# A change to a kernel

A Trainium2 kernel in raw Bass. Each change is traced through the code before it is run; then its result is given, and at the end why.

## The kernel

This version passes the check below.

~~~python
from contextlib import ExitStack
import concourse.bass as bass
from concourse import mybir
ALU = mybir.AluOpType
ACT = mybir.ActivationFunctionType
F32 = mybir.dt.float32
BF16 = mybir.dt.bfloat16
AX_X = mybir.AxisListType.X
P = 128
def xattn_moe_kernel(nc, x, ctx_in, wq, bq, wk, bk, wv, bv, wo, bo, router_w, router_b, expert_w, expert_b, out):
    B, SQ, DM = x.shape
    _, SK, DC = ctx_in.shape
    NE = router_w.shape[1]
    HEADS = 16
    DH = DM // HEADS
    C = DM // P
    HC = P // DH
    T = SQ // P
    NT = B * T
    CC = 2
    DCC = DC // CC
    HB = B // 2
    EPS = 1e-5
    SCALE = DH ** -0.5
    assert DM == 256 and SQ == 256 and T == 2 and C == 2 and B % 2 == 0
    x_v = x.rearrange("b (p i) d -> b p i d", i=T)
    out_v = out.rearrange("b (p i) d -> b p i d", i=T)
    with ExitStack() as ctx:
        def sb(name, shape, dt=F32):
            return ctx.enter_context(nc.sbuf_tensor(name, shape, dt))
        def sem(name):
            return ctx.enter_context(nc.semaphore(name))
        bank = [ctx.enter_context(nc.psum_tensor(f"bank{i}", [P, 512], F32)) for i in range(2)]
        s_ps = ctx.enter_context(nc.psum_tensor("s_ps", [P, 4, 512], F32))
        pv_ps = [ctx.enter_context(nc.psum_tensor(f"pv{i}", [P, 512], F32)) for i in range(2)]
        ident = sb("ident", [P, P])
        identb = sb("identb", [P, P], BF16)
        headmask = sb("headmask", [P, HC])
        sel = sb("sel", [P, HEADS, SK], BF16)
        onespair = sb("onespair", [P, 2, 32])
        iota_e = sb("iota_e", [P, NE])
        eps_half = sb("eps_half", [P, 2])
        wq_sb = sb("wq_sb", [P, C, DM])
        wk_sb = sb("wk_sb", [DCC, CC, DM])
        wv_sb = sb("wv_sb", [DCC, CC, DM])
        wo_sb = sb("wo_sb", [P, C, DM])
        wr_sb = sb("wr_sb", [P, C, NE])
        we_sb = sb("we_sb", [P, C, NE, DM])
        bq_sb = sb("bq_sb", [P, C])
        bq_s = sb("bq_s", [P, C])
        bk_sb = sb("bk_sb", [P, C])
        bv_sb = sb("bv_sb", [SK, DM])
        bo_sb = sb("bo_sb", [P, DM])
        br_sb = sb("br_sb", [P, NE])
        be_sb = sb("be_sb", [P, NE, DM])
        ctx_sb = sb("ctx_sb", [SK, B, DC])
        ctxT = sb("ctxT", [DCC, CC, B * SK])
        kT = sb("kT", [P, C, B * SK])
        kbd = sb("kbd", [P, C, B, HC, SK])
        vpad = sb("vpad", [P, B, HEADS, 32])
        x_sb = sb("x_sb", [P, B, T, DM])
        stats = sb("stats", [P, B, T, 6])
        mv = sb("mv", [P, B, T, 2])
        rstd = sb("rstd", [P, B, T])
        xn = sb("xn", [P, 2, T, DM])
        xnT = sb("xnT", [P, 2, C, SQ])
        qT = sb("qT", [P, C, B * SQ])
        smax = sb("smax", [P, 2, T, HEADS])
        nmax = sb("nmax", [P, 2, T, 2 * HEADS], BF16)
        nmaxT = sb("nmaxT", [P, 2, SQ], BF16)
        probs = sb("probs", [P, 4, 4, SQ])
        rden = sb("rden", [P, 2, SQ])
        attnT = sb("attnT", [P, 2, C, SQ])
        stats2 = sb("stats2", [P, B, T, 6])
        mv2 = sb("mv2", [P, B, T, 2])
        rstd2 = sb("rstd2", [P, B, T])
        xn2T = sb("xn2T", [P, C, B * SQ])
        lg = sb("lg", [P, NT, NE])
        lgm = sb("lgm", [P, NT, NE])
        elg = sb("elg", [P, NT, NE])
        lmx = sb("lmx", [P, NT])
        idx = sb("idx", [P, NT])
        cand = sb("cand", [P, NT, NE])
        gate = sb("gate", [P, NT])
        ohg = sb("ohg", [P, NT, NE])
        names = ("ones ident_z const wk wv wq bkq bv ctx wo bo router we be sem_bqs "
                 "ctxT ctxT_sb kT kT_sb kbd xT xT_sb q q_sb v v_sb vpad_z probs_z nmaxT_z "
                 "bn mv rstd xn xbo "
                 "mx smax nmh nml nmT nmT_sb st exp pv rdenp attn wo_ps x2 bn2 mv2 rstd2 xn2 x2T x2T_sb "
                 "lg_ps lg rt elg ffn acc ymine out").split()
        S = {n: sem("s_" + n) for n in names}
        s_x = [sem(f"s_xload{b}") for b in range(B)]
        def jobs_of(b):
            mx = [("mx", b + 1, k) for k in range(T * HEADS // 4)] + [("nm", b + 1, 0)] if b + 1 < B else []
            done = b >= 1
            groups = [mx[0:3], mx[3:6] + [("wo", b - 1, 0)] * done, mx[6:8] + [("x2T", b - 1, 0)] * done,
                      mx[8:9] + [("lg", b - 1, 0)] * done]
            return groups
        sched = [[("mx", 0, k) for k in range(T * HEADS // 4)] + [("nm", 0, 0)]]
        for b in range(B):
            sched += jobs_of(b)
        sched.append([("wo", B - 1, 0), ("x2T", B - 1, 0), ("lg", B - 1, 0)])
        def freed_by(job):
            kind, b, k = job
            return {"mx": (S["smax"], 8 * b + k + 1), "nm": (S["nmT_sb"], b + 1), "wo": (S["x2"], b + 1),
                    "x2T": (S["x2T_sb"], b + 1), "lg": (S["lg"], b + 1)}[kind]
        flat = [j for g in sched for j in g]
        slot_of = {j: n % 2 for n, j in enumerate(flat)}
        before = {j: (flat[n - 2] if n >= 2 else None) for n, j in enumerate(flat)}
        block = ctx.enter_context(nc.Block())
        @block.sync
        def _(sp):
            for b in range(B):
                sp.dma_start(x_sb[:, b, :, :], x_v[b]).then_inc(s_x[b], 16)
                if b == 1:
                    sp.dma_start(wq_sb[:], wq.rearrange("(c p) n -> p c n", p=P)).then_inc(S["wq"], 16)
            sp.dma_start(wo_sb[:], wo.rearrange("(c p) n -> p c n", p=P)).then_inc(S["wo"], 16)
            sp.dma_start(bo_sb[:], bo.unsqueeze(0).broadcast_to([P, DM])).then_inc(S["bo"], 16)
            sp.dma_start(wr_sb[:], router_w.rearrange("(c p) n -> p c n", p=P)).then_inc(S["router"], 16)
            sp.dma_start(br_sb[:], router_b.unsqueeze(0).broadcast_to([P, NE])).then_inc(S["router"], 16)
            for c in range(C):
                sp.dma_start(we_sb[:, c], expert_w[:, c * P:(c + 1) * P, :].rearrange("e p n -> p e n")).then_inc(S["we"], 16)
            sp.dma_start(be_sb[:].rearrange("p e n -> p (e n)"),
                         expert_b.rearrange("e n -> (e n)").unsqueeze(0).broadcast_to([P, NE * DM])).then_inc(S["be"], 16)
            for t in range(NT):
                sp.wait_ge(S["acc"], (2 * NE + 0) * (t + 1))
                if t % T == T - 1:
                    sp.dma_start(out_v[t // T], x_sb[:, t // T, :, :]).then_inc(S["out"], 16)
            sp.wait_ge(S["out"], 16 * B)
        @block.gpsimd
        def _(pool):
            g = nc.gpsimd
            g.memset(ident[:], 0.0).then_inc(S["ident_z"], 1)
            g.memset(identb[:], 0.0).then_inc(S["ident_z"], 1)
            g.memset(sel[:], 0.0).then_inc(S["ident_z"], 1)
            g.memset(headmask[:], 1.0).then_inc(S["ident_z"], 1)
            g.memset(onespair[:], 0.0).then_inc(S["ident_z"], 1)
            g.memset(eps_half[:], -0.5).then_inc(S["ident_z"], 1)
            g.iota(iota_e[:], pattern=[[1, NE]], base=0, channel_multiplier=0,
                   allow_small_or_imprecise_dtypes=True).then_inc(S["ident_z"], 1)
            pool.wait_ge(S["ident_z"], 7)
            for m in (ident, identb):
                g.affine_select(out=m[:], in_=m[:], compare_op=ALU.not_equal, fill=1.0, base=0,
                                pattern=[[-1, P]], channel_multiplier=1).then_inc(S["const"], 1)
            for par in range(2):
                g.memset(onespair[:, par, 16 * par:16 * par + 16], 1.0).then_inc(S["const"], 1)
            g.memset(vpad[:], 0.0).then_inc(S["vpad_z"], 1)
            g.affine_select(out=headmask[:], in_=headmask[:], compare_op=ALU.is_ge, fill=0.0, base=0,
                            pattern=[[-DH, HC]], channel_multiplier=1).then_inc(S["const"], 1)
            pool.wait_ge(S["const"], 5)
            g.affine_select(out=headmask[:], in_=headmask[:], compare_op=ALU.is_ge, fill=0.0, base=DH - 1,
                            pattern=[[DH, HC]], channel_multiplier=-1).then_inc(S["const"], 1)
            for half in range(2):
                pool.wait_ge(S["const"], 6 + half)
                g.affine_select(out=sel[:], in_=sel[:], compare_op=ALU.not_equal, fill=1.0, base=-HEADS * half,
                                pattern=[[-1, HEADS], [0, SK]], channel_multiplier=1).then_inc(S["const"], 1)
            g.memset(nmaxT[:], 0.0).then_inc(S["nmaxT_z"], 1)
            def inv_std(b, mv_, rstd_, ready, done):
                pool.wait_ge(S[ready], b + 1)
                g.tensor_tensor(rstd_[:, b, :], mv_[:, b, :, 1], eps_half[:, 0:T], ALU.pow).then_inc(S[done], 1)
            pool.wait_ge(S["const"], 8)
            for b in range(B):
                inv_std(b, mv, rstd, "mv", "rstd")
                pool.wait_ge(S["kT_sb"], 2 * (b // HB + 1))
                for c in range(C):
                    k_b = kT[:, c, b * SK:(b + 1) * SK]
                    g.tensor_tensor(kbd[:, c, b], k_b.unsqueeze(1).broadcast_to([P, HC, SK]),
                                    headmask[:].unsqueeze(2).broadcast_to([P, HC, SK]), ALU.mult).then_inc(S["kbd"], 1)
            for b in range(B):
                pool.wait_ge(S["xn"], T * (b + 1))
                if b == 0:
                    pool.wait_ge(S["bo"], 16)
                g.tensor_tensor(x_sb[:, b], x_sb[:, b], bo_sb[:].unsqueeze(1).broadcast_to([P, T, DM]),
                                ALU.add).then_inc(S["xbo"], 1)
            for b in range(B):
                inv_std(b, mv2, rstd2, "mv2", "rstd2")
        @block.scalar
        def _(act):
            a = nc.scalar
            act.dma_start(ctx_sb[:], ctx_in.rearrange("b s d -> s b d")).then_inc(S["ctx"], 16)
            act.dma_start(wk_sb[:], wk.rearrange("(c p) n -> p c n", p=DCC)).then_inc(S["wk"], 16)
            act.dma_start(bk_sb[:], bk.rearrange("(c p) -> p c", p=P), allow_slow_non_contiguous=True).then_inc(S["bkq"], 16)
            act.dma_start(bq_sb[:], bq.rearrange("(c p) -> p c", p=P), allow_slow_non_contiguous=True).then_inc(S["bkq"], 16)
            act.dma_start(wv_sb[:], wv.rearrange("(c p) n -> p c n", p=DCC)).then_inc(S["wv"], 16)
            act.dma_start(bv_sb[:], bv.unsqueeze(0).broadcast_to([SK, DM])).then_inc(S["bv"], 16)
            act.wait_ge(S["bkq"], 32)
            a.mul(bq_s[:], bq_sb[:], SCALE).then_inc(S["sem_bqs"], 1)
            act.wait_ge(S["sem_bqs"], 1)
            for n in range(4):
                c, half = n // 2, n % 2
                act.wait_ge(S["ctxT"], n + 1)
                a.copy(ctxT[:, c, half * HB * SK:(half + 1) * HB * SK],
                       s_ps[0:DCC, n, 0:HB * SK]).then_inc(S["ctxT_sb"], 1)
            kbanks = [bank[0], bank[1], pv_ps[0], pv_ps[1]]
            for n in range(4):
                half, m = n // 2, n % 2
                act.wait_ge(S["kT"], n + 1)
                a.activation(kT[:, m, half * HB * SK:(half + 1) * HB * SK], kbanks[n][:, 0:HB * SK], ACT.Identity,
                             bias=bk_sb[:, m:m + 1]).then_inc(S["kT_sb"], 1)
            for b in range(B):
                act.wait_ge(S["xT"], b + 1)
                if b >= 2:
                    act.wait_ge(S["q"], b - 1)
                a.copy(xnT[:, b % 2].rearrange("p c s -> p (c s)"), bank[b % 2][:]).then_inc(S["xT_sb"], 1)
                act.wait_ge(S["q"], b + 1)
                for m in range(C):
                    a.activation(qT[:, m, b * SQ:(b + 1) * SQ], s_ps[:, b % 2, m * SQ:(m + 1) * SQ], ACT.Identity,
                                 bias=bq_s[:, m:m + 1], scale=SCALE).then_inc(S["q_sb"], 1)
            def copy_nmaxT(b):
                act.wait_ge(S["nmT"], b + 1)
                if b == 0:
                    act.wait_ge(S["nmaxT_z"], 1)
                if b >= 2:
                    act.wait_ge(S["st"], 4 * (b - 1))
                src = bank[slot_of[("nm", b, 0)]][0:2 * HEADS, 0:P].bitcast(BF16)
                a.copy(nmaxT[0:2 * HEADS, b % 2, :], src).then_inc(S["nmT_sb"], 1)
            def copy_x2T(b):
                act.wait_ge(S["x2T"], b + 1)
                a.copy(xn2T[:, :, b * SQ:(b + 1) * SQ],
                       bank[slot_of[("x2T", b, 0)]][:].rearrange("p (c s) -> p c s", c=C)).then_inc(S["x2T_sb"], 1)
            copy_nmaxT(0)
            act.wait_ge(S["probs_z"], 1)
            for b in range(B):
                for q in range(4):
                    n = 4 * b + q
                    act.wait_ge(S["st"], n + 1)
                    if n >= 4:
                        act.wait_ge(S["pv"], (n - 4) // 2 + 1)
                    a.activation(probs[0:SK, n % 4].rearrange("p (a j) s -> p a (j s)", a=2),
                                 s_ps[0:SK, 2 * (n % 2):2 * (n % 2) + 2, :], ACT.Exp).then_inc(S["exp"], 1)
                    if q == 2 and b >= 1:
                        copy_x2T(b - 1)
                if b + 1 < B:
                    copy_nmaxT(b + 1)
            copy_x2T(B - 1)
            act.wait_ge(S["rt"], 2)
            a.activation(elg[:], lgm[:], ACT.Exp).then_inc(S["elg"], 1)
        @block.vector
        def _(dve):
            v = nc.vector
            def layer_norm(b, src, stats_, mv_, rstd_, names_, first):
                bn_, mv_n, rstd_n, xn_n = names_
                for i in range(T):
                    v.bn_stats(stats_[:, b, i, :], src[:, b, i, :]).then_inc(S[bn_], 1)
                for i in range(T):
                    dve.wait_ge(S[bn_], T * b + i + 1)
                    last = v.bn_aggr(mv_[:, b, i, :], stats_[:, b, i, :])
                    last.then_inc(S[bn_ + "a"], 1)
                dve.wait_ge(S[bn_ + "a"], T * (b + 1))
                v.tensor_scalar(mv_[:, b, :, 1], mv_[:, b, :, 1], EPS, None, ALU.add).then_inc(S[mv_n], 1)
            def normalise(b, src, mv_, rstd_, rstd_n, xn_n):
                dve.wait_ge(S[rstd_n], b + 1)
                for i in range(T):
                    v.tensor_scalar(xn[:, b % 2, i, :], src[:, b, i, :], mv_[:, b, i, 0:1], rstd_[:, b, i:i + 1],
                                    ALU.subtract, ALU.mult).then_inc(S[xn_n], 1)
            v.memset(probs[64:P], 0.0).then_inc(S["probs_z"], 1)
            S["bna"], S["bn2a"] = sem("s_bna"), sem("s_bn2a")
            for b in range(B + 1):
                if b < B:
                    dve.wait_ge(s_x[b], 16)
                    layer_norm(b, x_sb, stats, mv, rstd, ("bn", "mv", "rstd", "xn"), True)
                if b >= 1:
                    if b - 1 == 0:
                        dve.wait_ge(S["vpad_z"], 1)
                        dve.wait_ge(S["bv"], 16)
                    else:
                        pass
                if b < B:
                    if b >= 2:
                        dve.wait_ge(S["xT"], b - 1)
                    normalise(b, x_sb, mv, rstd, "rstd", "xn")
                if b >= 1:
                    n = b - 1
                    dve.wait_ge(S["v"], n + 1)
                    for par in range(2):
                        v.tensor_tensor(
                            vpad[0:SK, n].rearrange("p (j r) e -> p j r e", r=2)[:, :, par, 16 * par:16 * par + 16],
                            s_ps[0:SK, 2 + n % 2, 0:DM].rearrange("p (j r e) -> p j r e", r=2, e=DH)[:, :, par, :],
                            bv_sb[:].rearrange("p (j r e) -> p j r e", r=2, e=DH)[:, :, par, :],
                            ALU.add).then_inc(S["v_sb"], 1)
            def max_jobs(b, ks):
                for k in ks:
                    i, grp = k // 4, k % 4
                    dve.wait_ge(S["mx"], 8 * b + k + 1)
                    if b >= 2 and k == 0:
                        dve.wait_ge(S["nml"], b - 1)
                    v.tensor_reduce(smax[:, b % 2, i, 4 * grp:4 * grp + 4],
                                    bank[slot_of[("mx", b, k)]][:, 0:4 * SK].rearrange("p (h k) -> p h k", k=SK),
                                    AX_X, ALU.max).then_inc(S["smax"], 1)
            def neg_max(b):
                dve.wait_ge(S["smax"], 8 * (b + 1))
                if b >= 2:
                    dve.wait_ge(S["nmT"], b - 1)
                v.tensor_scalar(nmax[:, b % 2, :, 0:HEADS], smax[:, b % 2], -1.0, None, ALU.mult).then_inc(S["nmh"], 1)
                dve.wait_ge(S["nmh"], b + 1)
                v.scalar_tensor_tensor(out=nmax[:, b % 2, :, HEADS:2 * HEADS], in0=smax[:, b % 2], scalar=-1.0,
                                       in1=nmax[:, b % 2, :, 0:HEADS], op0=ALU.mult, op1=ALU.subtract).then_inc(S["nml"], 1)
            def divide(b, c):
                n = 2 * b + c
                dve.wait_ge(S["pv"], n + 1)
                if n >= 1:
                    dve.wait_ge(S["attn"], n)
                v.reciprocal(rden[:, c], pv_ps[c][:, SQ:2 * SQ]).then_inc(S["rdenp"], 1)
                dve.wait_ge(S["rdenp"], n + 1)
                if b >= 2:
                    dve.wait_ge(S["wo_ps"], b - 1)
                v.tensor_tensor(attnT[:, b % 2, c], pv_ps[c][:, 0:SQ], rden[:, c], ALU.mult).then_inc(S["attn"], 1)
            def residual(b):
                dve.wait_ge(S["wo_ps"], b + 1)
                dve.wait_ge(S["xbo"], b + 1)
                v.tensor_tensor(x_sb[:, b], bank[slot_of[("wo", b, 0)]][:].rearrange("p (i d) -> p i d", i=T),
                                x_sb[:, b], ALU.add).then_inc(S["x2"], 1)
                dve.wait_ge(S["x2"], b + 1)
                layer_norm(b, x_sb, stats2, mv2, rstd2, ("bn2", "mv2", "rstd2", "xn2"), False)
            def norm2(b):
                if b >= 2:
                    dve.wait_ge(S["x2T"], b - 1)
                normalise(b, x_sb, mv2, rstd2, "rstd2", "xn2")
            def logits(b):
                dve.wait_ge(S["lg_ps"], b + 1)
                v.tensor_tensor(lg[:, T * b:T * b + T],
                                bank[slot_of[("lg", b, 0)]][:, 0:T * NE].rearrange("p (i e) -> p i e", i=T),
                                br_sb[:].unsqueeze(1).broadcast_to([P, T, NE]), ALU.add).then_inc(S["lg"], 1)
            max_jobs(0, range(8))
            neg_max(0)
            dve.wait_ge(S["router"], 32)
            for b in range(B):
                if b >= 1:
                    divide(b - 1, 1)
                if b + 1 < B:
                    max_jobs(b + 1, range(0, 6))
                if b >= 1:
                    residual(b - 1)
                if b + 1 < B:
                    max_jobs(b + 1, range(6, 8))
                    neg_max(b + 1)
                if b >= 1:
                    norm2(b - 1)
                divide(b, 0)
                if b >= 1:
                    logits(b - 1)
            divide(B - 1, 1)
            residual(B - 1)
            norm2(B - 1)
            logits(B - 1)
            dve.wait_ge(S["lg"], B)
            v.tensor_reduce(lmx[:], lg[:], AX_X, ALU.max).then_inc(S["rt"], 1)
            dve.wait_ge(S["rt"], 1)
            v.tensor_tensor(lgm[:], lg[:], lmx[:].unsqueeze(2).broadcast_to([P, NT, NE]), ALU.subtract).then_inc(S["rt"], 1)
            dve.wait_ge(S["rt"], 2)
            v.tensor_scalar(cand[:], lgm[:], 0.0, float(NE), ALU.is_lt, ALU.mult).then_inc(S["rt"], 1)
            dve.wait_ge(S["rt"], 3)
            v.tensor_tensor(cand[:], cand[:], iota_e[:].unsqueeze(1).broadcast_to([P, NT, NE]), ALU.add).then_inc(S["rt"], 1)
            dve.wait_ge(S["rt"], 4)
            v.tensor_reduce(idx[:], cand[:], AX_X, ALU.min).then_inc(S["rt"], 1)
            dve.wait_ge(S["rt"], 5)
            v.tensor_tensor(ohg[:], cand[:], idx[:].unsqueeze(2).broadcast_to([P, NT, NE]), ALU.is_equal).then_inc(S["rt"], 1)
            dve.wait_ge(S["elg"], 1)
            v.tensor_reduce(gate[:], elg[:], AX_X, ALU.add).then_inc(S["rt"], 1)
            dve.wait_ge(S["rt"], 7)
            v.reciprocal(gate[:], gate[:]).then_inc(S["rt"], 1)
            dve.wait_ge(S["rt"], 8)
            v.tensor_tensor(ohg[:], ohg[:], gate[:].unsqueeze(2).broadcast_to([P, NT, NE]), ALU.mult).then_inc(S["rt"], 1)
            dve.wait_ge(S["rt"], 9)
            dve.wait_ge(S["be"], 16)
            n = 0
            for t in range(NT):
                y = x_sb[:, t // T, t % T, :]
                for e in range(NE):
                    if n:
                        dve.wait_ge(S["acc"], n)
                    v.scalar_tensor_tensor(out=y, in0=be_sb[:, e, :], scalar=ohg[:, t, e:e + 1], in1=y,
                                           op0=ALU.mult, op1=ALU.add).then_inc(S["acc"], 1)
                    n += 1
                    g = (NE // 2) * t + e // 2
                    dve.wait_ge(S["ffn"], g + 1)
                    dve.wait_ge(S["acc"], n)
                    v.scalar_tensor_tensor(out=y, in0=s_ps[:, g % 4, (e % 2) * DM:(e % 2 + 1) * DM],
                                           scalar=ohg[:, t, e:e + 1], in1=y,
                                           op0=ALU.mult, op1=ALU.add).then_inc(S["acc"], 1)
                    n += 1
        @block.tensor
        def _(pe):
            m_ = nc.tensor.matmul
            pe.wait_ge(S["const"], 8)
            pe.wait_ge(S["ctx"], 16)
            for n in range(4):
                c, half = n // 2, n % 2
                for b in range(HB):
                    last = nc.tensor.transpose(s_ps[0:DCC, n, b * SK:(b + 1) * SK],
                                               ctx_sb[:, half * HB + b, c * DCC:(c + 1) * DCC], ident[0:SK, 0:SK])
                last.then_inc(S["ctxT"], 1)
            kbanks = [bank[0], bank[1], pv_ps[0], pv_ps[1]]
            pe.wait_ge(S["wk"], 16)
            for n in range(4):
                half, m = n // 2, n % 2
                pe.wait_ge(S["ctxT_sb"], half + 3)
                for c in range(CC):
                    last = m_(kbanks[n][:, 0:HB * SK], wk_sb[:, c, m * P:(m + 1) * P],
                              ctxT[:, c, half * HB * SK:(half + 1) * HB * SK], start=(c == 0), stop=(c == CC - 1))
                last.then_inc(S["kT"], 1)
            pe.wait_ge(S["wv"], 16)
            pe.wait_ge(S["wq"], 16)
            pe.wait_ge(S["ctxT_sb"], 4)
            def values(b):
                if b >= 2:
                    pe.wait_ge(S["v_sb"], 2 * (b - 1))
                for c in range(CC):
                    last = m_(s_ps[0:SK, 2 + b % 2, 0:DM], ctxT[:, c, b * SK:(b + 1) * SK], wv_sb[:, c, :],
                              start=(c == 0), stop=(c == CC - 1))
                last.then_inc(S["v"], 1)
            def x_transposes(b):
                pe.wait_ge(S["xn"], T * (b + 1))
                if b >= 2:
                    pe.wait_ge(S["xT_sb"], b - 1)
                else:
                    pe.wait_ge(S["kT_sb"], b + 1)
                for c in range(C):
                    for i in range(T):
                        last = nc.tensor.transpose(bank[b % 2][:, c * SQ + i * P:c * SQ + (i + 1) * P],
                                                   xn[:, b % 2, i, c * P:(c + 1) * P], ident[:])
                last.then_inc(S["xT"], 1)
            def queries(b):
                pe.wait_ge(S["xT_sb"], b + 1)
                if b >= 2:
                    pe.wait_ge(S["q_sb"], 2 * (b - 1))
                for m in range(C):
                    for c in range(C):
                        last = m_(s_ps[:, b % 2, m * SQ:(m + 1) * SQ], wq_sb[:, c, m * P:(m + 1) * P],
                                  xnT[:, b % 2, c, :], start=(c == 0), stop=(c == C - 1))
                last.then_inc(S["q"], 1)
            for b in range(B):
                x_transposes(b)
                values(b)
                queries(b)
            def job(j):
                kind, b, k = j
                dst = bank[slot_of[j]]
                if before[j] is not None:
                    pe.wait_ge(*freed_by(before[j]))
                if kind == "mx":
                    i, grp = k // 4, k % 4
                    c, h0 = grp // 2, 4 * (grp % 2)
                    pe.wait_ge(S["kbd"], 2 * b + c + 1)
                    m_(dst[:, 0:4 * SK], qT[:, c, b * SQ + i * P:b * SQ + (i + 1) * P],
                       kbd[:, c, b, h0:h0 + 4, :].rearrange("p h k -> p (h k)"), start=True, stop=True).then_inc(S["mx"], 1)
                elif kind == "nm":
                    pe.wait_ge(S["nml"], b + 1)
                    d = dst[0:2 * HEADS, 0:P].bitcast(BF16)
                    for i in range(T):
                        last = nc.tensor.transpose(d[:, i * P:(i + 1) * P], nmax[:, b % 2, i, :], identb[:])
                    last.then_inc(S["nmT"], 1)
                elif kind == "wo":
                    pe.wait_ge(S["attn"], 2 * (b + 1))
                    for i in range(T):
                        for c in range(C):
                            last = m_(dst[:, i * DM:(i + 1) * DM], attnT[:, b % 2, c, i * P:(i + 1) * P], wo_sb[:, c, :],
                                      start=(c == 0), stop=(c == C - 1))
                    last.then_inc(S["wo_ps"], 1)
                elif kind == "x2T":
                    pe.wait_ge(S["xn2"], T * (b + 1))
                    for c in range(C):
                        for i in range(T):
                            last = nc.tensor.transpose(dst[:, c * SQ + i * P:c * SQ + (i + 1) * P],
                                                       xn[:, b % 2, i, c * P:(c + 1) * P], ident[:])
                    last.then_inc(S["x2T"], 1)
                else:
                    pe.wait_ge(S["x2T_sb"], b + 1)
                    for i in range(T):
                        for c in range(C):
                            last = m_(dst[:, i * NE:(i + 1) * NE], xn2T[:, c, b * SQ + i * P:b * SQ + (i + 1) * P],
                                      wr_sb[:, c, :], start=(c == 0), stop=(c == C - 1))
                    last.then_inc(S["lg_ps"], 1)
            def scores(n):
                b, c, par = n // 4, n % 4 // 2, n % 2
                if n >= 2:
                    pe.wait_ge(S["exp"], n - 1)
                for j in range(4):
                    hl = 2 * j + par
                    dst = s_ps[0:SK, 2 * (n % 2) + j // 2, (j % 2) * SQ:(j % 2 + 1) * SQ]
                    m_(dst, kbd[:, c, b, hl, :], qT[:, c, b * SQ:(b + 1) * SQ], start=True, stop=False)
                    last = m_(dst, sel[:, HC * c + hl, :], nmaxT[:, b % 2, :], start=False, stop=True)
                last.then_inc(S["st"], 1)
            def weighted(n):
                b, c, par = n // 4, n % 4 // 2, n % 2
                pe.wait_ge(S["exp"], n + 1)
                if par == 0 and b >= 1:
                    pe.wait_ge(S["attn"], 2 * (b - 1) + c + 1)
                for j in range(4):
                    m_(pv_ps[c][32 * j:32 * j + 32, 0:SQ], vpad[:, b, HC * c + 2 * j + par, :], probs[:, n % 4, j, :],
                       start=(par == 0), stop=(par == 1))
                if par == 1:
                    for r in range(2):
                        for j in range(4):
                            last = m_(pv_ps[c][32 * j:32 * j + 32, SQ:2 * SQ], onespair[:, r, :],
                                      probs[:, (n - 1 + r) % 4, j, :], start=(r == 0), stop=(r == 1))
                    last.then_inc(S["pv"], 1)
            pe.wait_ge(S["q_sb"], 2 * B)
            pe.wait_ge(S["v_sb"], 2 * B)
            for j in sched[0]:
                job(j)
            pe.wait_ge(S["wo"], 16)
            pe.wait_ge(S["router"], 32)
            for n in range(4 * B):
                b = n // 4
                if n % 4 == 0:
                    pe.wait_ge(S["nmT_sb"], b + 1)
                scores(n)
                if n >= 1:
                    weighted(n - 1)
                for j in sched[1 + n]:
                    job(j)
            weighted(4 * B - 1)
            for j in sched[-1]:
                job(j)
            pe.wait_ge(S["we"], 16 * C)
            pe.wait_ge(S["exp"], 4 * B)
            for t in range(NT):
                for e2 in range(NE // 2):
                    g = (NE // 2) * t + e2
                    if g >= 4:
                        pe.wait_ge(S["acc"], 4 * (g - 4) + 4)
                    for c in range(C):
                        last = m_(s_ps[:, g % 4, :], xn2T[:, c, t * P:(t + 1) * P],
                                  we_sb[:, c, 2 * e2:2 * e2 + 2, :].rearrange("p e n -> p (e n)"),
                                  start=(c == 0), stop=(c == C - 1))
                    last.then_inc(S["ffn"], 1)
_INS = ['x', 'ctx_768', 'L0_xattn_Wq', 'L0_xattn_bq', 'L0_xattn_Wk', 'L0_xattn_bk', 'L0_xattn_Wv', 'L0_xattn_bv',
        'L0_xattn_Wo', 'L0_xattn_bo', 'L0_ffn_router_w', 'L0_ffn_router_b', 'L0_ffn_expert_w', 'L0_ffn_expert_b']
_OUTS = [((8, 256, 256), 'float32')]
def kernel(**inputs):
    import numpy as _np
    import concourse.bacc as _bacc
    from concourse import mybir as _mybir
    from concourse.bass_utils import run_bass_kernel_spmd as _run
    nc = _bacc.Bacc("TRN2", target_bir_lowering=False, num_devices=1)
    arrays, args = {}, []
    for name in _INS:
        a = _np.ascontiguousarray(inputs[name])
        arrays[f"in_{name}_dram"] = a
        args.append(nc.dram_tensor(f"in_{name}_dram", a.shape, _mybir.dt.from_np(a.dtype), kind="ExternalInput").ap())
    for i, (shape, dtype) in enumerate(_OUTS):
        dt = _mybir.dt.from_np(_np.dtype(dtype))
        args.append(nc.dram_tensor(f"out_{i}_dram", shape, dt, kind="ExternalOutput").ap())
    xattn_moe_kernel(nc, *args)
    r = _run(nc, [arrays], core_ids=[0])
    got = tuple(r.results[0][f"out_{i}_dram"] for i in range(len(_OUTS)))
    return got[0]
~~~

## The check

Each version is built for the chip and then run in the instruction-level simulator with its race detector on. The run must end, and the outputs must be finite and agree with the reference within bounds. A version can fail by a data race, a semaphore race, a deadlock, NaN or inf, wrong values, a read of memory that it has not written, or a refusal by the build. The simulator fills memory that was never written with NaN and refuses most reads of bytes that still belong to an earlier tile. The race detector takes semaphore waits and drains, with what follows from them, as order. Queue order serves between TensorE's matmuls and transposes, except in the row-tile case below; on another engine it does not order a compute instruction's write after an earlier compute instruction's read, whatever the distance. It also counts as data races, when nothing orders them, two engines on one PSUM bank and 32-partition quadrant, reads included; two matmuls from different row tiles of one tiling mode into one bank and quadrant; and two Pool instructions in which different Q7 cores both read or both write the same 16 partitions, the cores being counted from each operand's start partition. A wait on an engine's compute instruction covers its earlier compute instructions. Most reads of SBUF or PSUM bytes last written under another tensor's name are refused, padding included.

## Change 1, to the kernel above

~~~diff
--- before.py
+++ after.py
@@ -21,10 +21,15 @@
     DCC = DC // CC
     HB = B // 2
     EPS = 1e-5
+    QBLK, KBLK = (0, 0, 0, 1, 1, 2), (0, 1, 2, 0, 1, 0)
+    NBLK = len(QBLK)
+    QRING = 3
     SCALE = DH ** -0.5
     assert DM == 256 and SQ == 256 and T == 2 and C == 2 and B % 2 == 0
     x_v = x.rearrange("b (p i) d -> b p i d", i=T)
     out_v = out.rearrange("b (p i) d -> b p i d", i=T)
+    q_dram = nc.dram_tensor("q_parts", (B, 3, DM, SQ), BF16, kind="Internal").ap()
+    k_dram = nc.dram_tensor("k_parts", (3, DM, B * SK), BF16, kind="Internal").ap()
     with ExitStack() as ctx:
         def sb(name, shape, dt=F32):
             return ctx.enter_context(nc.sbuf_tensor(name, shape, dt))
@@ -35,7 +40,6 @@
         pv_ps = [ctx.enter_context(nc.psum_tensor(f"pv{i}", [P, 512], F32)) for i in range(2)]
         ident = sb("ident", [P, P])
         identb = sb("identb", [P, P], BF16)
-        headmask = sb("headmask", [P, HC])
         sel = sb("sel", [P, HEADS, SK], BF16)
         onespair = sb("onespair", [P, 2, 32])
         iota_e = sb("iota_e", [P, NE])
@@ -56,7 +60,13 @@
         ctx_sb = sb("ctx_sb", [SK, B, DC])
         ctxT = sb("ctxT", [DCC, CC, B * SK])
         kT = sb("kT", [P, C, B * SK])
-        kbd = sb("kbd", [P, C, B, HC, SK])
+        kr = sb("kr", [P, C, B * SK])
+        kpart = sb("kpart", [P, 3, C, B * SK], BF16)
+        kst = sb("kst", [NBLK * DH, HEADS, B * SK], BF16)
+        q32 = sb("q32", [P, 2, C, SQ])
+        qr = sb("qr", [P, 2, C, SQ])
+        qpart = sb("qpart", [P, 2, 3, C, SQ], BF16)
+        qst = sb("qst", [NBLK * DH, QRING, HEADS, SQ], BF16)
         vpad = sb("vpad", [P, B, HEADS, 32])
         x_sb = sb("x_sb", [P, B, T, DM])
         stats = sb("stats", [P, B, T, 6])
@@ -64,7 +74,6 @@
         rstd = sb("rstd", [P, B, T])
         xn = sb("xn", [P, 2, T, DM])
         xnT = sb("xnT", [P, 2, C, SQ])
-        qT = sb("qT", [P, C, B * SQ])
         smax = sb("smax", [P, 2, T, HEADS])
         nmax = sb("nmax", [P, 2, T, 2 * HEADS], BF16)
         nmaxT = sb("nmaxT", [P, 2, SQ], BF16)
@@ -84,11 +93,12 @@
         gate = sb("gate", [P, NT])
         ohg = sb("ohg", [P, NT, NE])
         names = ("ones ident_z const wk wv wq bkq bv ctx wo bo router we be sem_bqs "
-                 "ctxT ctxT_sb kT kT_sb kbd xT xT_sb q q_sb v v_sb vpad_z probs_z nmaxT_z "
+                 "ctxT ctxT_sb kT kT_sb kh kr km kl kwr krd xT xT_sb q q_sb qh qr qm ql qwr v v_sb vpad_z probs_z nmaxT_z "
                  "bn mv rstd xn xbo "
                  "mx smax nmh nml nmT nmT_sb st exp pv rdenp attn wo_ps x2 bn2 mv2 rstd2 xn2 x2T x2T_sb "
                  "lg_ps lg rt elg ffn acc ymine out").split()
         S = {n: sem("s_" + n) for n in names}
+        s_qrd = [sem(f"s_qrd{i}") for i in range(QRING)]
         s_x = [sem(f"s_xload{b}") for b in range(B)]
         def jobs_of(b):
             mx = [("mx", b + 1, k) for k in range(T * HEADS // 4)] + [("nm", b + 1, 0)] if b + 1 < B else []
@@ -112,8 +122,24 @@
         def _(sp):
             for b in range(B):
                 sp.dma_start(x_sb[:, b, :, :], x_v[b]).then_inc(s_x[b], 16)
-                if b == 1:
+                if b == 0:
                     sp.dma_start(wq_sb[:], wq.rearrange("(c p) n -> p c n", p=P)).then_inc(S["wq"], 16)
+            sp.wait_ge(S["kl"], 2 * 1)
+            sp.dma_start(k_dram.rearrange("t (c p) k -> p t c k", p=P), kpart[:]).then_inc(S["kwr"], 16)
+            sp.wait_ge(S["kwr"], 16)
+            for i, part in enumerate(KBLK):
+                sp.dma_start(kst[i * DH:(i + 1) * DH], k_dram[part].rearrange("(h d) k -> d h k", d=DH)).then_inc(S["krd"], 16)
+            def query_rows(b):
+                sp.wait_ge(S["ql"], b + 1)
+                sp.dma_start(q_dram[b].rearrange("t (c p) s -> p t c s", p=P), qpart[:, b % 2]).then_inc(S["qwr"], 16)
+                if b >= QRING:
+                    sp.wait_ge(S["st"], 4 * (b - QRING + 1))
+                sp.wait_ge(S["qwr"], 16 * (b + 1))
+                for i, part in enumerate(QBLK):
+                    sp.dma_start(qst[i * DH:(i + 1) * DH, b % QRING],
+                                 q_dram[b, part].rearrange("(h d) s -> d h s", d=DH)).then_inc(s_qrd[b % QRING], 16)
+            for b in range(QRING):
+                query_rows(b)
             sp.dma_start(wo_sb[:], wo.rearrange("(c p) n -> p c n", p=P)).then_inc(S["wo"], 16)
             sp.dma_start(bo_sb[:], bo.unsqueeze(0).broadcast_to([P, DM])).then_inc(S["bo"], 16)
             sp.dma_start(wr_sb[:], router_w.rearrange("(c p) n -> p c n", p=P)).then_inc(S["router"], 16)
@@ -122,6 +148,8 @@
                 sp.dma_start(we_sb[:, c], expert_w[:, c * P:(c + 1) * P, :].rearrange("e p n -> p e n")).then_inc(S["we"], 16)
             sp.dma_start(be_sb[:].rearrange("p e n -> p (e n)"),
                          expert_b.rearrange("e n -> (e n)").unsqueeze(0).broadcast_to([P, NE * DM])).then_inc(S["be"], 16)
+            for b in range(QRING, B):
+                query_rows(b)
             for t in range(NT):
                 sp.wait_ge(S["acc"], (2 * NE + 0) * (t + 1))
                 if t % T == T - 1:
@@ -133,39 +161,35 @@
             g.memset(ident[:], 0.0).then_inc(S["ident_z"], 1)
             g.memset(identb[:], 0.0).then_inc(S["ident_z"], 1)
             g.memset(sel[:], 0.0).then_inc(S["ident_z"], 1)
-            g.memset(headmask[:], 1.0).then_inc(S["ident_z"], 1)
             g.memset(onespair[:], 0.0).then_inc(S["ident_z"], 1)
             g.memset(eps_half[:], -0.5).then_inc(S["ident_z"], 1)
             g.iota(iota_e[:], pattern=[[1, NE]], base=0, channel_multiplier=0,
                    allow_small_or_imprecise_dtypes=True).then_inc(S["ident_z"], 1)
-            pool.wait_ge(S["ident_z"], 7)
+            pool.wait_ge(S["ident_z"], 6)
             for m in (ident, identb):
                 g.affine_select(out=m[:], in_=m[:], compare_op=ALU.not_equal, fill=1.0, base=0,
                                 pattern=[[-1, P]], channel_multiplier=1).then_inc(S["const"], 1)
             for par in range(2):
                 g.memset(onespair[:, par, 16 * par:16 * par + 16], 1.0).then_inc(S["const"], 1)
             g.memset(vpad[:], 0.0).then_inc(S["vpad_z"], 1)
-            g.affine_select(out=headmask[:], in_=headmask[:], compare_op=ALU.is_ge, fill=0.0, base=0,
-                            pattern=[[-DH, HC]], channel_multiplier=1).then_inc(S["const"], 1)
-            pool.wait_ge(S["const"], 5)
-            g.affine_select(out=headmask[:], in_=headmask[:], compare_op=ALU.is_ge, fill=0.0, base=DH - 1,
-                            pattern=[[DH, HC]], channel_multiplier=-1).then_inc(S["const"], 1)
             for half in range(2):
-                pool.wait_ge(S["const"], 6 + half)
+                if half:
+                    pool.wait_ge(S["const"], 5)
                 g.affine_select(out=sel[:], in_=sel[:], compare_op=ALU.not_equal, fill=1.0, base=-HEADS * half,
                                 pattern=[[-1, HEADS], [0, SK]], channel_multiplier=1).then_inc(S["const"], 1)
             g.memset(nmaxT[:], 0.0).then_inc(S["nmaxT_z"], 1)
             def inv_std(b, mv_, rstd_, ready, done):
                 pool.wait_ge(S[ready], b + 1)
                 g.tensor_tensor(rstd_[:, b, :], mv_[:, b, :, 1], eps_half[:, 0:T], ALU.pow).then_inc(S[done], 1)
-            pool.wait_ge(S["const"], 8)
+            pool.wait_ge(S["const"], 6)
+            def query_low(b):
+                pool.wait_ge(S["qm"], b + 1)
+                g.tensor_tensor(qpart[:, b % 2, 2], qr[:, b % 2], qpart[:, b % 2, 1], ALU.subtract).then_inc(S["ql"], 1)
             for b in range(B):
                 inv_std(b, mv, rstd, "mv", "rstd")
-                pool.wait_ge(S["kT_sb"], 2 * (b // HB + 1))
-                for c in range(C):
-                    k_b = kT[:, c, b * SK:(b + 1) * SK]
-                    g.tensor_tensor(kbd[:, c, b], k_b.unsqueeze(1).broadcast_to([P, HC, SK]),
-                                    headmask[:].unsqueeze(2).broadcast_to([P, HC, SK]), ALU.mult).then_inc(S["kbd"], 1)
+                if b >= 1:
+                    query_low(b - 1)
+            query_low(B - 1)
             for b in range(B):
                 pool.wait_ge(S["xn"], T * (b + 1))
                 if b == 0:
@@ -197,6 +221,8 @@
                 act.wait_ge(S["kT"], n + 1)
                 a.activation(kT[:, m, half * HB * SK:(half + 1) * HB * SK], kbanks[n][:, 0:HB * SK], ACT.Identity,
                              bias=bk_sb[:, m:m + 1]).then_inc(S["kT_sb"], 1)
+            act.wait_ge(S["kT_sb"], 4)
+            a.copy(kpart[:, 0], kT[:]).then_inc(S["kh"], 1)
             for b in range(B):
                 act.wait_ge(S["xT"], b + 1)
                 if b >= 2:
@@ -204,8 +230,14 @@
                 a.copy(xnT[:, b % 2].rearrange("p c s -> p (c s)"), bank[b % 2][:]).then_inc(S["xT_sb"], 1)
                 act.wait_ge(S["q"], b + 1)
                 for m in range(C):
-                    a.activation(qT[:, m, b * SQ:(b + 1) * SQ], s_ps[:, b % 2, m * SQ:(m + 1) * SQ], ACT.Identity,
+                    if b >= 2:
+                        act.wait_ge(S["qr"], b - 1)
+                    a.activation(q32[:, b % 2, m], s_ps[:, b % 2, m * SQ:(m + 1) * SQ], ACT.Identity,
                                  bias=bq_s[:, m:m + 1], scale=SCALE).then_inc(S["q_sb"], 1)
+                act.wait_ge(S["q_sb"], 2 * (b + 1))
+                if b >= 2:
+                    act.wait_ge(S["qwr"], 16 * (b - 1))
+                a.copy(qpart[:, b % 2, 0], q32[:, b % 2]).then_inc(S["qh"], 1)
             def copy_nmaxT(b):
                 act.wait_ge(S["nmT"], b + 1)
                 if b == 0:
@@ -255,21 +287,36 @@
                                     ALU.subtract, ALU.mult).then_inc(S[xn_n], 1)
             v.memset(probs[64:P], 0.0).then_inc(S["probs_z"], 1)
             S["bna"], S["bn2a"] = sem("s_bna"), sem("s_bn2a")
-            for b in range(B + 1):
+            def key_parts():
+                dve.wait_ge(S["kh"], 1)
+                v.tensor_tensor(kr[:], kT[:], kpart[:, 0], ALU.subtract).then_inc(S["kr"], 1)
+                dve.wait_ge(S["kr"], 1)
+                v.tensor_copy(kpart[:, 1], kr[:]).then_inc(S["km"], 1)
+                dve.wait_ge(S["km"], 1)
+                v.tensor_tensor(kpart[:, 2], kr[:], kpart[:, 1], ALU.subtract).then_inc(S["kl"], 2)
+            def query_parts(b):
+                dve.wait_ge(S["qh"], b + 1)
+                if b >= 2:
+                    dve.wait_ge(S["ql"], b - 1)
+                v.tensor_tensor(qr[:, b % 2], q32[:, b % 2], qpart[:, b % 2, 0], ALU.subtract).then_inc(S["qr"], 1)
+                dve.wait_ge(S["qr"], b + 1)
+                v.tensor_copy(qpart[:, b % 2, 1], qr[:, b % 2]).then_inc(S["qm"], 1)
+            for b in range(B + 2):
+                if b == 1:
+                    key_parts()
+                if b >= 2:
+                    query_parts(b - 2)
                 if b < B:
                     dve.wait_ge(s_x[b], 16)
                     layer_norm(b, x_sb, stats, mv, rstd, ("bn", "mv", "rstd", "xn"), True)
-                if b >= 1:
-                    if b - 1 == 0:
-                        dve.wait_ge(S["vpad_z"], 1)
-                        dve.wait_ge(S["bv"], 16)
-                    else:
-                        pass
+                if b == 1:
+                    dve.wait_ge(S["vpad_z"], 1)
+                    dve.wait_ge(S["bv"], 16)
                 if b < B:
                     if b >= 2:
                         dve.wait_ge(S["xT"], b - 1)
                     normalise(b, x_sb, mv, rstd, "rstd", "xn")
-                if b >= 1:
+                if 1 <= b <= B:
                     n = b - 1
                     dve.wait_ge(S["v"], n + 1)
                     for par in range(2):
@@ -382,7 +429,7 @@
         @block.tensor
         def _(pe):
             m_ = nc.tensor.matmul
-            pe.wait_ge(S["const"], 8)
+            pe.wait_ge(S["const"], 2)
             pe.wait_ge(S["ctx"], 16)
             for n in range(4):
                 c, half = n // 2, n % 2
@@ -441,9 +488,11 @@
                 if kind == "mx":
                     i, grp = k // 4, k % 4
                     c, h0 = grp // 2, 4 * (grp % 2)
-                    pe.wait_ge(S["kbd"], 2 * b + c + 1)
-                    m_(dst[:, 0:4 * SK], qT[:, c, b * SQ + i * P:b * SQ + (i + 1) * P],
-                       kbd[:, c, b, h0:h0 + 4, :].rearrange("p h k -> p (h k)"), start=True, stop=True).then_inc(S["mx"], 1)
+                    pe.wait_ge(s_qrd[b % QRING], 16 * NBLK * (b // QRING + 1))
+                    for j in range(4):
+                        last = m_(dst[:, j * SK:(j + 1) * SK], qst[:, b % QRING, HC * c + h0 + j, i * P:(i + 1) * P],
+                                  kst[:, HC * c + h0 + j, b * SK:(b + 1) * SK], start=True, stop=True)
+                    last.then_inc(S["mx"], 1)
                 elif kind == "nm":
                     pe.wait_ge(S["nml"], b + 1)
                     d = dst[0:2 * HEADS, 0:P].bitcast(BF16)
@@ -478,7 +527,8 @@
                 for j in range(4):
                     hl = 2 * j + par
                     dst = s_ps[0:SK, 2 * (n % 2) + j // 2, (j % 2) * SQ:(j % 2 + 1) * SQ]
-                    m_(dst, kbd[:, c, b, hl, :], qT[:, c, b * SQ:(b + 1) * SQ], start=True, stop=False)
+                    m_(dst, kst[:, HC * c + hl, b * SK:(b + 1) * SK], qst[:, b % QRING, HC * c + hl, :],
+                       start=True, stop=False)
                     last = m_(dst, sel[:, HC * c + hl, :], nmaxT[:, b % 2, :], start=False, stop=True)
                 last.then_inc(S["st"], 1)
             def weighted(n):
@@ -497,6 +547,8 @@
                     last.then_inc(S["pv"], 1)
             pe.wait_ge(S["q_sb"], 2 * B)
             pe.wait_ge(S["v_sb"], 2 * B)
+            pe.wait_ge(S["krd"], 16 * NBLK)
+            pe.wait_ge(S["const"], 6)
             for j in sched[0]:
                 job(j)
             pe.wait_ge(S["wo"], 16)
~~~

### Trace

1. The hunks, in order.
   - Constants: `QBLK`, `KBLK`, `NBLK` = 6 and `QRING` = 3 are added, with DRAM scratch `q_dram` and `k_dram` in bf16.
   - SBUF: `headmask`, `kbd` and `qT` go. `kr`, `kpart`, `kst`, `q32`, `qr`, `qpart` and `qst` come.
   - Semaphores: `kbd` goes. `kh kr km kl kwr krd qh qr qm ql qwr` and three `s_qrd` come.
   - SP: the `wq` load moves to b == 0. A key round trip and `query_rows(b)` are added, with b = 0..2 before the weight loads and b = 3..7 after them.
   - Pool: the headmask work and the kbd products go, the `ident_z` and `const` counts change, and `query_low` is added.
   - ACT: the copy into `kpart[:, 0]` is added. Queries go to `q32`, then to `qpart[.., 0]`.
   - DVE: `key_parts` and `query_parts` are added and the loop runs to B + 2.
   - PE: the `const` waits change. `mx` and `scores` read `qst` and `kst`, with waits on `s_qrd` and `krd`.

2. Arithmetic of the split. The pairs of (QBLK, KBLK) are (0,0), (0,1), (0,2), (1,0), (1,1), (2,0), so all products down to second order are kept. The three bf16 parts are the value, the residual rounded, and the residual of that. DH = 256/16 = 16, so 6 blocks fill 96 partitions. `kst` and `qst` are declared with 96 rows and all six DMAs write 16 rows each. A matmul over `kst[:, ...]` and `qst[:, ...]` has K = 96 on both sides, both bf16. Head index `HC * c + h0 + j` = 8c + h0 + j agrees with row order (h d) of the 256 rows. Closed.

3. Counts. `ident_z` is now raised by ident, identb, sel, onespair, eps_half and iota: 6, and the wait is 6. `const` gets 2 + 2 + 2 = 6; waits of 2, 5 and 6 match the identities, the first sel half and the end. `kl` is raised by 2 once, and the wait is for 2. `krd` gets 6 × 16 = 96 and the wait is for 96.

4. Is there space? B = 8 from `_OUTS`. SK, DC and NE are not printed. The new tensors take 38912 + 52·SK·B bytes: kr 8·SK·B, kpart 12·SK·B, kst 32·SK·B, q32 and qr 4096 each, qpart 6144, qst 24576. Those removed (kbd 64·SK·B, qT 16384, headmask 32) take off 16416 + 64·SK·B. Growth is 22496 − 12·SK·B; with SK = 77 that is 15104 bytes. The total cannot be formed without SK, DC and NE, so a refusal for space is possible but not shown.

5. Buffer reuse in the query chain. `q32` slot b % 2 is rewritten by ACT after `act.wait_ge(S["qr"], b - 1)`; that DVE read itself followed `qh`, so ACT's own copy read is covered. `qr` is rewritten after `ql` ≥ b − 1, which follows `qm`, so both readers are done. `qpart[.., 0]` is rewritten after `act.wait_ge(S["qwr"], 16 * (b - 1))`, which is the completion of write b − 2; parts 1 and 2 follow it through `qh` and `qm`. No unordered access appears here.

6. DMA order. The Trainium skill says a DMA that reads what an earlier DMA wrote needs the first one's full completion count. SP waits `kwr` ≥ 16 and `qwr` ≥ 16·(b + 1) before the reads, and only one q write is in flight at a time. Ring slot b % 3 is reloaded after `sp.wait_ge(S["st"], 4 * (b - QRING + 1))`, so `s_qrd` cannot be raised for the next trip before PE has finished the last. These orders hold, but they put a wait on attention progress inside SP's stream.

7. Does that wait meet something that must run before attention? `query_rows` on SP:
   - b = 0, 1, 2: wait `ql` ≥ 1, 2, 3; write; wait `qwr` ≥ 16, 32, 48; read. No `st` wait.
   - b = 3: wait `ql` ≥ 4; issue the write, so `qwr` reaches 64; then `sp.wait_ge(S["st"], 4)`.
   - b = 4: its write is issued only after that wait has ended.

   The weight loads between b = 2 and b = 3 have no waits.

8. Who raises `st`? Only `scores(n)` on PE, after `pe.wait_ge(S["q_sb"], 2 * B)`, that is 16. All of batch 0's scores are needed for `st` = 4. So `st` stays 0 until ACT has issued both `q_sb` increments for b = 7.

9. ACT's query loop, by trips:
   - b = 2: `qwr` ≥ 16, met by write 0.
   - b = 5: `qwr` ≥ 64, met by write 3, which was issued before SP's `st` wait.
   - b = 6: the two activations wait `qr` ≥ 5 and raise `q_sb` to 14; then `act.wait_ge(S["qwr"], 80)` needs write 4.
   - b = 7 is behind that wait, so `q_sb` stays at 14.

   Write 4 needs SP past `st` ≥ 4; `st` needs PE past `q_sb` ≥ 16; `q_sb` = 16 needs ACT past `qwr` ≥ 80. That is a closed cycle.

10. Could another path open it? `qwr` is raised only by the q writes, all on SP's stream in order. The exp part of ACT's stream is after the loop, so it gives no help. PE's `x_transposes`, `values` and `queries` do not raise `st`. The cycle does not depend on timing or on SK, DC and NE; it needs only B = 8 and QRING = 3.

11. Is there an earlier stop? DVE does `query_parts(b - 2)` at trip b, before that trip's layer norm; Pool does `inv_std(b)` and then `query_low(b - 1)`. Pool's `query_low(1)` at its trip 2 needs DVE's `query_parts(1)` at trip 3, and DVE's trip 2 needs only `rstd` 3, already raised. No cycle there. `key_parts` at DVE trip 1 needs `kh`, raised by ACT before its x loop. `wq` is loaded before SP's first new wait. The first trips run.

12. PE's new products. The four `start=True` matmuls of one `mx` job write disjoint columns of one bank and each is complete alone, so clearing the bits of the bank loses nothing. In `scores`, each start/stop pair ends before the next start. All use the full row tile, since K is 96 or 128. Closed.

13. Weighing. Data order, counts and arithmetic close, and space remains an open possibility. The certain fault is the wait cycle of SP on `st`, ACT on `qwr` ≥ 80 and PE on `q_sb` ≥ 16. The forecast is a deadlock before the first score is computed, on every schedule.

Verdict before the run: it deadlocks (chance of passing: 3 in 100).

### Result

The version deadlocked.

~~~text
DeadlockException: Deadlock detected!
simulate(): machine quiescent with 8 timeline(s) still parked — deadlock:
  Core 0: ACT waits for SP, SP waits for PE, PE waits for ACT.
  Core 0: ACT is stuck at I-368 (TensorCopy, kernel.py:240): s_qwr (Sem133) is 64 and must be >= 80. SP I-115 (DMACopy, kernel.py:134) would add 16, but comes 7 instructions after I-107, where SP is stuck; 3 more instructions would add to it.
  Core 0: SP is stuck at I-107 (EventSemaphore, just before kernel.py:139): s_st (Sem150) is 0 and must be >= 4. PE I-1970 (Matmult, kernel.py:532) would add 1, but comes 56 instructions after I-1901, where PE is stuck; 31 more instructions would add to it.
  Core 0: PE is stuck at I-1901 (EventSemaphore, just before kernel.py:476): s_xT_sb (Sem126) is 7 and must be >= 8. ACT I-371 (TensorCopy, kernel.py:230) would add 1, but comes 2 instructions after I-368, where ACT is stuck.
  Core 0: PL is stuck at I-235 (TensorTensor, kernel.py:187): s_qm (Sem131) is 6 and must be >= 7. DVE I-680 (TensorCopy, kernel.py:303) would add 1, but comes 2 instructions after I-677, where DVE is stuck; 1 more instruction would add to it.
  Core 0: DVE is stuck at I-677 (EventSemaphore, just before kernel.py:301): s_qh (Sem129) is 6 and must be >= 7. ACT I-368 (TensorCopy, kernel.py:240) would add 1, but ACT is stuck at it; 1 more instruction would add to it.
~~~

## Trying a fix

Step 9 found this cycle: the ACT line's s_qwr, 64 of 80, and the SP line's s_st, 0 of 4. The PE line stops earlier, at s_xT_sb, 7 of 8. Writes to q_dram must not queue behind the qst ring's wait.

~~~diff
--- before.py
+++ after.py
@@ -130,15 +130,17 @@
             for i, part in enumerate(KBLK):
                 sp.dma_start(kst[i * DH:(i + 1) * DH], k_dram[part].rearrange("(h d) k -> d h k", d=DH)).then_inc(S["krd"], 16)
-            def query_rows(b):
+            def query_write(b):
                 sp.wait_ge(S["ql"], b + 1)
                 sp.dma_start(q_dram[b].rearrange("t (c p) s -> p t c s", p=P), qpart[:, b % 2]).then_inc(S["qwr"], 16)
+                sp.wait_ge(S["qwr"], 16 * (b + 1))
+            def query_read(b):
                 if b >= QRING:
                     sp.wait_ge(S["st"], 4 * (b - QRING + 1))
-                sp.wait_ge(S["qwr"], 16 * (b + 1))
                 for i, part in enumerate(QBLK):
                     sp.dma_start(qst[i * DH:(i + 1) * DH, b % QRING],
                                  q_dram[b, part].rearrange("(h d) s -> d h s", d=DH)).then_inc(s_qrd[b % QRING], 16)
             for b in range(QRING):
-                query_rows(b)
+                query_write(b)
+                query_read(b)
             sp.dma_start(wo_sb[:], wo.rearrange("(c p) n -> p c n", p=P)).then_inc(S["wo"], 16)
             sp.dma_start(bo_sb[:], bo.unsqueeze(0).broadcast_to([P, DM])).then_inc(S["bo"], 16)
@@ -150,5 +152,7 @@
                          expert_b.rearrange("e n -> (e n)").unsqueeze(0).broadcast_to([P, NE * DM])).then_inc(S["be"], 16)
             for b in range(QRING, B):
-                query_rows(b)
+                query_write(b)
+            for b in range(QRING, B):
+                query_read(b)
             for t in range(NT):
                 sp.wait_ge(S["acc"], (2 * NE + 0) * (t + 1))
~~~

All eight writes now finish without `st`, so ACT gets `qwr` 80 and 96 and PE passes its query loop. Each write still completes before the next, and `q_dram` has a place per batch. Slot reloads keep their `st` wait, and batch 3's maxima run after the scores that release slot 0. No tensor or count changes. The remaining risk is a fault in the attention phase, which the first run never reached. Chance of passing: 85 in 100.

The patched version passed the check.

The pass confirms that freeing the `q_dram` writes from the `st` wait opens the cycle, and that no second fault showed in the attention phase; the patched version was not run on a chip. The patch cures the fault and keeps the split and the three-slot ring. It gives up little: batch 3's reads now also wait for writes 6 and 7. By the wait order alone `QRING` = 5 would also open the cycle, but it takes 16384 more bytes per partition, and whether they fit in SBUF is not shown.

## Why change 1 failed

The deciding rule comes from the code: each stream runs its waits in order, so a transfer placed behind a wait inherits it, even when its own destination is free. `q_dram` has a place for every batch; only the reads into `qst` need the ring's order. The original kernel had no cycle here: queries stayed in `qT`, and SP never waited on `st`. The Trainium skill lists unsatisfiable semaphore waits as a cause of kernel hangs, so a chip would hang too (not run).

The trace in hindsight. Steps 7 to 9 decided it, and they hold. Step 13 is false in "PE on `q_sb` ≥ 16": PE stopped earlier, in `queries(7)`, and never reached that later wait. Step 11 is false in "DVE's trip 2 needs only `rstd` 3": that trip also waits on `qh` ≥ 1, `s_x[2]`, `xT` ≥ 1 and `v` ≥ 2, among others, though no cycle follows. SK = 77 in step 4 is a guess. The space doubt of that step is settled: the failing version built, and the patched version keeps the same tensors.

To carry over. When an engine's stream gains a wait on a later phase, check whether anything behind that wait is needed for the earlier phase to finish, such as a transfer that frees a buffer. For a ring, run the loop past the ring depth.
